# Embedding-pick stage of the DLRM tower: one-hot construction shared by two engines, id rows double-buffered, pad zeroing moved, order of the picked tables reversed

A Trainium2 kernel in raw Bass, reviewed for correctness before it was run.

## The reference

~~~python
import numpy as np
import jax
import jax.numpy as jnp
def _softmax(x, axis=-1):
    return jax.nn.softmax(x, axis=axis)
def _gelu(x):
    return jax.nn.gelu(x, approximate=True)
def _silu(x):
    return jax.nn.silu(x)
def _sigmoid(x):
    return jax.nn.sigmoid(x)
def _layernorm(x, axis=-1, eps=1e-05):
    m = jnp.mean(x, axis=axis, keepdims=True)
    v = jnp.var(x, axis=axis, keepdims=True)
    return (x - m) / jnp.sqrt(v + eps)
def _scatter_add(tgt, idx, src, axis=0):
    return tgt.at[idx].add(src)
def _segment_sum(src, seg, n):
    return jax.ops.segment_sum(src, seg, n)
kernel_name = 'mk_dlrm_tower_d1_rec_r8_4334e6'
def setup_inputs(seed: int=0):
    np.random.seed(seed)
    _w = jnp.asarray
    def _rec_inputs():
        import jax
        import jax.numpy as jnp
        _tk = jax.random.key(seed)
        dense_ctx = jax.random.normal(jax.random.fold_in(_tk, 190), (512, 16), jnp.float32)
        ids = jnp.stack([jax.random.randint(jax.random.fold_in(_tk, 200 + f), (512,), 0, v, jnp.int32) for f, v in enumerate([125000, 12500, 12500, 1250, 12500, 1000, 12500, 1250, 1250, 12500, 1000, 12500, 1000, 1250, 12500, 1250, 1250, 1250, 1250, 12500, 1250, 1250, 1250, 1000, 1000, 1000, 1250])], axis=1)
        tbl_0 = 0.05 * jax.random.normal(jax.random.fold_in(_tk, 500 + 0), (125000, 128), jnp.float32)
        tbl_1 = 0.05 * jax.random.normal(jax.random.fold_in(_tk, 500 + 1), (12500, 128), jnp.float32)
        tbl_2 = 0.05 * jax.random.normal(jax.random.fold_in(_tk, 500 + 2), (12500, 128), jnp.float32)
        tbl_3 = 0.05 * jax.random.normal(jax.random.fold_in(_tk, 500 + 3), (1250, 128), jnp.float32)
        tbl_4 = 0.05 * jax.random.normal(jax.random.fold_in(_tk, 500 + 4), (12500, 128), jnp.float32)
        tbl_5 = 0.05 * jax.random.normal(jax.random.fold_in(_tk, 500 + 5), (1000, 128), jnp.float32)
        tbl_6 = 0.05 * jax.random.normal(jax.random.fold_in(_tk, 500 + 6), (12500, 128), jnp.float32)
        tbl_7 = 0.05 * jax.random.normal(jax.random.fold_in(_tk, 500 + 7), (1250, 128), jnp.float32)
        tbl_8 = 0.05 * jax.random.normal(jax.random.fold_in(_tk, 500 + 8), (1250, 128), jnp.float32)
        tbl_9 = 0.05 * jax.random.normal(jax.random.fold_in(_tk, 500 + 9), (12500, 128), jnp.float32)
        tbl_10 = 0.05 * jax.random.normal(jax.random.fold_in(_tk, 500 + 10), (1000, 128), jnp.float32)
        tbl_11 = 0.05 * jax.random.normal(jax.random.fold_in(_tk, 500 + 11), (12500, 128), jnp.float32)
        tbl_12 = 0.05 * jax.random.normal(jax.random.fold_in(_tk, 500 + 12), (1000, 128), jnp.float32)
        tbl_13 = 0.05 * jax.random.normal(jax.random.fold_in(_tk, 500 + 13), (1250, 128), jnp.float32)
        tbl_14 = 0.05 * jax.random.normal(jax.random.fold_in(_tk, 500 + 14), (12500, 128), jnp.float32)
        tbl_15 = 0.05 * jax.random.normal(jax.random.fold_in(_tk, 500 + 15), (1250, 128), jnp.float32)
        tbl_16 = 0.05 * jax.random.normal(jax.random.fold_in(_tk, 500 + 16), (1250, 128), jnp.float32)
        tbl_17 = 0.05 * jax.random.normal(jax.random.fold_in(_tk, 500 + 17), (1250, 128), jnp.float32)
        tbl_18 = 0.05 * jax.random.normal(jax.random.fold_in(_tk, 500 + 18), (1250, 128), jnp.float32)
        tbl_19 = 0.05 * jax.random.normal(jax.random.fold_in(_tk, 500 + 19), (12500, 128), jnp.float32)
        tbl_20 = 0.05 * jax.random.normal(jax.random.fold_in(_tk, 500 + 20), (1250, 128), jnp.float32)
        tbl_21 = 0.05 * jax.random.normal(jax.random.fold_in(_tk, 500 + 21), (1250, 128), jnp.float32)
        tbl_22 = 0.05 * jax.random.normal(jax.random.fold_in(_tk, 500 + 22), (1250, 128), jnp.float32)
        tbl_23 = 0.05 * jax.random.normal(jax.random.fold_in(_tk, 500 + 23), (1000, 128), jnp.float32)
        tbl_24 = 0.05 * jax.random.normal(jax.random.fold_in(_tk, 500 + 24), (1000, 128), jnp.float32)
        tbl_25 = 0.05 * jax.random.normal(jax.random.fold_in(_tk, 500 + 25), (1000, 128), jnp.float32)
        tbl_26 = 0.05 * jax.random.normal(jax.random.fold_in(_tk, 500 + 26), (1250, 128), jnp.float32)
        _rk = jax.random.fold_in(_tk, 7)
        W_top1 = 0.0521996 * jax.random.normal(jax.random.fold_in(_tk, 801), (367, 512), jnp.float32)
        W_top2 = 0.0441942 * jax.random.normal(jax.random.fold_in(_tk, 802), (512, 256), jnp.float32)
        W_top3 = 0.0625 * jax.random.normal(jax.random.fold_in(_tk, 803), (256, 1), jnp.float32)
        b_top1 = jnp.zeros((512,), jnp.float32)
        b_top2 = jnp.zeros((256,), jnp.float32)
        return (dense_ctx, ids, tbl_0, tbl_1, tbl_2, tbl_3, tbl_4, tbl_5, tbl_6, tbl_7, tbl_8, tbl_9, tbl_10, tbl_11, tbl_12, tbl_13, tbl_14, tbl_15, tbl_16, tbl_17, tbl_18, tbl_19, tbl_20, tbl_21, tbl_22, tbl_23, tbl_24, tbl_25, tbl_26, W_top1, b_top1, W_top2, b_top2, W_top3)
    dense_ctx, ids, tbl_0, tbl_1, tbl_2, tbl_3, tbl_4, tbl_5, tbl_6, tbl_7, tbl_8, tbl_9, tbl_10, tbl_11, tbl_12, tbl_13, tbl_14, tbl_15, tbl_16, tbl_17, tbl_18, tbl_19, tbl_20, tbl_21, tbl_22, tbl_23, tbl_24, tbl_25, tbl_26, W_top1, b_top1, W_top2, b_top2, W_top3 = _rec_inputs()
    def _L0_rec_setup():
        import jax, jax.numpy as jnp
        import numpy as np
        NUM_FEATURES = 27
        EMBED_DIM = 128
        BATCH = 4096
        key = jax.random.key(seed)
        inputs = jax.random.normal(key, (BATCH, NUM_FEATURES, EMBED_DIM), dtype=jnp.float32)
        return {'inputs': inputs}
    _L0_rec_all = _L0_rec_setup()
    _L0_rec_in = {k: v for k, v in _L0_rec_all.items() if k in ()}
    del _L0_rec_all
    return {'dense_ctx': dense_ctx, 'ids': ids, 'tbl_0': tbl_0, 'tbl_1': tbl_1, 'tbl_2': tbl_2, 'tbl_3': tbl_3, 'tbl_4': tbl_4, 'tbl_5': tbl_5, 'tbl_6': tbl_6, 'tbl_7': tbl_7, 'tbl_8': tbl_8, 'tbl_9': tbl_9, 'tbl_10': tbl_10, 'tbl_11': tbl_11, 'tbl_12': tbl_12, 'tbl_13': tbl_13, 'tbl_14': tbl_14, 'tbl_15': tbl_15, 'tbl_16': tbl_16, 'tbl_17': tbl_17, 'tbl_18': tbl_18, 'tbl_19': tbl_19, 'tbl_20': tbl_20, 'tbl_21': tbl_21, 'tbl_22': tbl_22, 'tbl_23': tbl_23, 'tbl_24': tbl_24, 'tbl_25': tbl_25, 'tbl_26': tbl_26, 'W_top1': W_top1, 'b_top1': b_top1, 'W_top2': W_top2, 'b_top2': b_top2, 'W_top3': W_top3}
def reference(dense_ctx, ids, tbl_0, tbl_1, tbl_2, tbl_3, tbl_4, tbl_5, tbl_6, tbl_7, tbl_8, tbl_9, tbl_10, tbl_11, tbl_12, tbl_13, tbl_14, tbl_15, tbl_16, tbl_17, tbl_18, tbl_19, tbl_20, tbl_21, tbl_22, tbl_23, tbl_24, tbl_25, tbl_26, W_top1, b_top1, W_top2, b_top2, W_top3):
    import jax
    import jax.numpy as jnp
    def _L0_rec_ref(inputs):
        import jax, jax.numpy as jnp
        import numpy as np
        NUM_FEATURES = 27
        EMBED_DIM = 128
        BATCH = 4096
        interactions = jnp.einsum('bnd,bmd->bnm', inputs, inputs)
        n = inputs.shape[1]
        i, j = jnp.triu_indices(n, k=1)
        return interactions[:, i, j]
    e = jnp.stack([tbl_0[ids[:, 0]], tbl_1[ids[:, 1]], tbl_2[ids[:, 2]], tbl_3[ids[:, 3]], tbl_4[ids[:, 4]], tbl_5[ids[:, 5]], tbl_6[ids[:, 6]], tbl_7[ids[:, 7]], tbl_8[ids[:, 8]], tbl_9[ids[:, 9]], tbl_10[ids[:, 10]], tbl_11[ids[:, 11]], tbl_12[ids[:, 12]], tbl_13[ids[:, 13]], tbl_14[ids[:, 14]], tbl_15[ids[:, 15]], tbl_16[ids[:, 16]], tbl_17[ids[:, 17]], tbl_18[ids[:, 18]], tbl_19[ids[:, 19]], tbl_20[ids[:, 20]], tbl_21[ids[:, 21]], tbl_22[ids[:, 22]], tbl_23[ids[:, 23]], tbl_24[ids[:, 24]], tbl_25[ids[:, 25]], tbl_26[ids[:, 26]]], axis=1)
    z = _L0_rec_ref(e)
    z = z.reshape(z.shape[0], -1)
    h = jnp.concatenate([z, dense_ctx], axis=1)
    h = jnp.maximum(h @ W_top1 + b_top1, 0.0)
    h = jnp.maximum(h @ W_top2 + b_top2, 0.0)
    y = h @ W_top3
    return y
_drawn_inputs = setup_inputs
def setup_inputs(seed=0):
    import zlib
    import numpy as np
    out = dict(_drawn_inputs(seed))
    spreads = {'b_top1': (0.0, 0.1), 'b_top2': (0.0, 0.1)}
    factors = {}
    for name, (base, spread) in spreads.items():
        noise = np.random.default_rng([zlib.crc32(name.encode()), seed]).standard_normal(out[name].shape)
        drawn = base * np.exp(spread * noise) if base else spread * noise
        out[name] = jnp.asarray(drawn.astype(out[name].dtype))
    for name, factor in factors.items():
        out[name] = (out[name] * factor).astype(out[name].dtype)
    return out
~~~

## The kernel before

This version passed the check below.

~~~python
import concourse.bass as bass
from concourse import mybir
from contextlib import ExitStack
def dlrm_tower(nc, dense_rows, ids, picked_ids, gathered_tables, picked_tables,
               w1_chunks, b1_cols, w2, b2_cols, w3_cols, out):
    fp32 = mybir.dt.float32
    bf16 = mybir.dt.bfloat16
    fp16 = mybir.dt.float16
    i32 = mybir.dt.int32
    ALU = mybir.AluOpType
    ACT = mybir.ActivationFunctionType
    P = 128
    B, FG = ids.shape
    FP = picked_ids.shape[0]
    F = FG + FP
    D = gathered_tables[0].shape[1]
    T = B // P
    S = 4
    G = P // S
    Q = 32
    QUADS = [list(range(f, min(f + 4, FG))) for f in range(0, FG, 4)]
    NQ = len(QUADS)
    GB = 4
    GU = 2 * GB
    U = G // GU
    J = F - 1
    W = (J - TAIL) // 2
    DN = dense_rows.shape[0]
    BLOCK_ROWS = [W * W, W * W, W * W, J * TAIL]
    ROWS = BLOCK_ROWS[:3] + [BLOCK_ROWS[3] + DN]
    NC = len(ROWS)
    N1 = w2.shape[0] // P
    N2 = w2.shape[1] // P
    ORDER = [0, 2, 1, 3]
    V = 125
    CH = [t.shape[0] // V for t in picked_tables]
    CM = max(CH)
    BUFS = 2
    ctx = ExitStack()
    with ctx:
        def sb(name, shape, dt=fp32):
            return ctx.enter_context(nc.sbuf_tensor(name, shape, dt))
        def pb(name, shape, dt=fp32):
            return ctx.enter_context(nc.psum_tensor(name, shape, dt))
        def sem(name):
            return ctx.enter_context(nc.semaphore(name))
        ids_sb = sb("ids_sb", [P, T, FG], i32)
        pick_ids = sb("pick_ids", [V, FP, B], i32)
        pick_half = sb("pick_half", [V, 2, B], fp16)
        row_int = sb("row_int", [V, 2, CM], i32)
        row_no = sb("row_no", [V, 2, CM])
        table = sb("table", [V, 2, CM, D])
        parts = sb("parts", [V, BUFS, 2, CM, D], mybir.dt.float32r)
        hot = sb("hot", [V, BUFS, CM, B], mybir.dt.float32r)
        ident = sb("ident", [P, P])
        rows = sb("rows", [P, 2, FG, D])
        ET = sb("ET", [P, T, G, S, Q])
        gram = sb("gram", [P, 2, J, G])
        zT = sb("zT", [P, T, NC, P])
        w1_sb = sb("w1_sb", [P, NC, N1 * P])
        w2_sb = sb("w2_sb", [P, N1, N2 * P])
        w3_sb = sb("w3_sb", [P, N2])
        b1_sb = sb("b1_sb", [P, N1])
        b2_sb = sb("b2_sb", [P, N2])
        h1 = sb("h1", [P, N1, P])
        h2 = sb("h2", [P, N2, P])
        y_sb = sb("y_sb", [1, B])
        psT = pb("psT", [P, 2, 4, P])
        psG = pb("psG", [P, 2, 2, 512])
        psH = pb("psH", [P, 2, 4, P])
        psY = psH[0:1, 0, 3, :]
        def h1_psum(t, n):
            return psG[:, n // 2, n % 2, 0:P] if t == T - 1 else psH[:, n // 2, n % 2, :]
        psP = psG[:, :, 0, :]
        blocks = nc.dram_tensor("pair_blocks", (T, 2, P, W * G), fp32, kind="Internal").ap()
        tail = nc.dram_tensor("pair_tail", (T, P, TAIL * G), fp32, kind="Internal").ap()
        ids_in = sem("ids_in")
        ident_zero = sem("ident_zero")
        ident_ready = sem("ident_ready")
        pad_zero = sem("pad_zero")
        gram_zero = sem("gram_zero")
        w1_in = sem("w1_in")
        w2_in = sem("w2_in")
        small_in = sem("small_in")
        dense_in = sem("dense_in")
        gathered = [[sem(f"gathered_{t}_{q}") for q in range(NQ)] for t in range(T)]
        pick_ids_in = [sem(f"pick_ids_in_{k}") for k in range(FP)]
        row_int_ready = sem("row_int_ready")
        row_no_ready = sem("row_no_ready")
        table_in = [sem(f"table_in_{k}") for k in range(FP)]
        half_ready = sem("half_ready")
        hot_ready = sem("hot_ready")
        high_ready = sem("high_ready")
        rest_ready = sem("rest_ready")
        middle_ready = sem("middle_ready")
        low_ready = sem("low_ready")
        filled = sem("filled")
        picked = sem("picked")
        picked_out = sem("picked_out")
        et_dve = sem("et_dve")
        et_act = sem("et_act")
        multiplied = sem("multiplied")
        gram_dve = sem("gram_dve")
        gram_act = sem("gram_act")
        blocks_out = [sem(f"blocks_out_{t}") for t in range(T)]
        tail_out = [sem(f"tail_out_{t}") for t in range(T)]
        chunk_in = [[sem(f"chunk_in_{t}_{c}") for c in range(NC)] for t in range(T)]
        l1_done = sem("l1_done")
        l2_done = sem("l2_done")
        l3_done = sem("l3_done")
        h1_dve = sem("h1_dve")
        h1_act = sem("h1_act")
        h2_dve = sem("h2_dve")
        h2_act = sem("h2_act")
        y_ready = sem("y_ready")
        out_done = sem("out_done")
        BY_DVE = [n >= NQ and n % 2 == 0 for n in range(T * NQ)]
        def wait_copied(eng, n):
            if sum(BY_DVE[:n]):
                eng.wait_ge(et_dve, sum(BY_DVE[:n]))
            if n - sum(BY_DVE[:n]):
                eng.wait_ge(et_act, n - sum(BY_DVE[:n]))
        def quad_views(n):
            fs = QUADS[n % NQ]
            return (ET[:, n // NQ, :, :, fs[0]:fs[-1] + 1],
                    psT[:, n % 2, 0:len(fs), :].rearrange("d f (s g) -> d g s f", s=S))
        def unit_views(m, s):
            t, u = divmod(m, U)
            src = psG[Q * s:Q * s + J, m % 2, :, 0:GB * S * J].rearrange(
                "i b (g c) -> i b g c", c=S * J)[:, :, :, J * s:J * (s + 1)]
            dst = gram[Q * s:Q * s + J, t % 2, :, GU * u:GU * (u + 1)].rearrange("i j (b g) -> i b g j", g=GB)
            return dst, src
        steps = []
        for t in range(T):
            for u in range(U):
                steps.append(("unit", U * t + u))
                if t < T - 1 and u >= 1:
                    steps.append(("quad", NQ * (t + 1) + u - 1))
            if t < T - 1:
                rest = [("quad", NQ * (t + 1) + q) for q in range(U - 1, NQ)]
                layers = [("layer1", t - 1), ("layer2", t - 1), ("layer3", t - 1)] if t >= 1 else []
                for x in range(max(len(rest), len(layers))):
                    steps += layers[x:x + 1] + rest[x:x + 1]
        steps += [("layer1", T - 2), ("layer2", T - 2), ("chunk", 0), ("chunk", 1), ("layer3", T - 2),
                  ("chunk", 2), ("chunk", 3), ("relu1", T - 1), ("layer2", T - 1), ("layer3", T - 1)]
        block = ctx.enter_context(nc.Block())
        @block.sync
        def _(sp):
            sp.dma_start(ids_sb[:, :, :], ids.rearrange("(t p) f -> p t f", p=P)).then_inc(ids_in, 16)
            for k in range(FP):
                if k >= 1:
                    sp.dma_start(pick_ids[:, k, :], picked_ids[k].partition_broadcast(V)).then_inc(pick_ids_in[k], 16)
                if k >= 2:
                    sp.wait_ge(low_ready, k - 1)
                sp.dma_start(table[:, k % 2, 0:CH[k], :],
                             picked_tables[k].rearrange("(p c) d -> p c d", c=CH[k])).then_inc(table_in[k], 16)
            sp.dma_start(w1_sb[:, :, :], w1_chunks).then_inc(w1_in, 16)
            sp.dma_start(zT[BLOCK_ROWS[3]:ROWS[3], :, 3, :],
                         dense_rows.rearrange("k (t p) -> k t p", p=P)).then_inc(dense_in, 16)
            sp.dma_start(w2_sb[:, :, :], w2.rearrange("(k p) n -> p k n", p=P)).then_inc(w2_in, 16)
            sp.dma_start(b1_sb[:, :], b1_cols).then_inc(small_in, 16)
            sp.dma_start(b2_sb[:, :], b2_cols).then_inc(small_in, 16)
            sp.dma_start(w3_sb[:, :], w3_cols).then_inc(small_in, 16)
            def read_rows(t, c, block, i0, ni, w):
                src = block.rearrange("(s i) (j g) -> s i j g", s=S, g=G)[:, i0:i0 + ni, :, :].rearrange(
                    "s i j g -> (i j) s g")
                sp.dma_start(zT[0:ni * w, t, c, :].rearrange("r (s g) -> r s g", s=S), src
                             ).then_inc(chunk_in[t][c], 16)
            for t in range(T):
                sp.wait_ge(gram_dve, U * (t + 1))
                sp.wait_ge(gram_act, U * (t + 1))
                sp.dma_start(blocks[t].rearrange("b p c -> p b c"),
                             gram[:, t % 2, 0:2 * W, :].rearrange("p (b j) g -> p b (j g)", b=2)
                             ).then_inc(blocks_out[t], 16)
                sp.dma_start(tail[t], gram[:, t % 2, 2 * W:J, :].rearrange("p j g -> p (j g)")
                             ).then_inc(tail_out[t], 16)
                sp.wait_ge(blocks_out[t], 16)
                read_rows(t, 0, blocks[t, 0], 0, W, W)
                read_rows(t, 1, blocks[t, 1], 0, W, W)
                read_rows(t, 2, blocks[t, 1], W, W, W)
                sp.wait_ge(tail_out[t], 16)
                read_rows(t, 3, tail[t], 0, J, TAIL)
            sp.wait_ge(y_ready, T)
            sp.dma_start(out.rearrange("b o -> o b"), y_sb[:, :]).then_inc(out_done, 16)
            sp.wait_ge(out_done, 16)
        @block.gpsimd
        def _(pool):
            pool.memset(ident[:, :], 0.0).then_inc(ident_zero, 1)
            pool.wait_ge(ident_zero, 1)
            pool.affine_select(out=ident[:, :], in_=ident[:, :], compare_op=ALU.not_equal, fill=1.0, base=0,
                               pattern=[[-1, P]], channel_multiplier=1).then_inc(ident_ready, 1)
            pool.iota(row_int[:, 0, :], pattern=[[1, CM]], base=0, channel_multiplier=min(CH)).then_inc(row_int_ready, 1)
            pool.iota(row_int[:, 1, :], pattern=[[1, CM]], base=0, channel_multiplier=max(CH)).then_inc(row_int_ready, 1)
            pool.wait_ge(ids_in, 16)
            for t in range(T):
                if t >= 2:
                    pool.wait_ge(filled, NQ * (t - 1))
                for q in range(NQ):
                    for f in QUADS[q]:
                        pool.indirect_dma_start(
                            out=rows[:, t % 2, f, :], out_offset=None, in_=gathered_tables[f],
                            in_offset=bass.IndirectOffsetOnAxis(ap=ids_sb[:, t, f:f + 1], axis=0),
                        ).then_inc(gathered[t][q], 16)
        @block.tensor
        def _(pe):
            def transposes(n):
                t, q = divmod(n, NQ)
                pe.wait_ge(gathered[t][q], 16 * len(QUADS[q]))
                if n >= 2:
                    wait_copied(pe, n - 1)
                for x, f in enumerate(QUADS[q]):
                    last = pe.transpose(psT[:, n % 2, x, :], rows[:, t % 2, f, :], ident[:, :])
                last.then_inc(filled, 1)
            def pick(k):
                if k >= 2:
                    pe.wait_ge(picked_out, k - 1)
                for x, ready in enumerate((high_ready, low_ready)):
                    pe.wait_ge(ready, k + 1)
                    for c in range(CH[k]):
                        if x == 0:
                            pe.wait_ge(hot_ready, sum(CH[:k]) + c + 1)
                        last = pe.matmul(psP[:, k % 2, :], parts[:, k % BUFS, x, c, :], hot[:, k % BUFS, c, :],
                                         start=x == 0 and c == 0, stop=x == 1 and c == CH[k] - 1)
                last.then_inc(picked, 1)
            def product_unit(m):
                t, u = divmod(m, U)
                if u == 0:
                    wait_copied(pe, NQ * (t + 1))
                if m == 0:
                    pe.wait_ge(picked_out, FP)
                if m >= 2:
                    pe.wait_ge(gram_dve, m - 1)
                    pe.wait_ge(gram_act, m - 1)
                for x in range(GU):
                    group = ET[:, t, GU * u + x, :, :]
                    stationary = group.rearrange("d s f -> d (s f)")[:, 0:Q * (S - 1) + J]
                    o = psG[0:Q * (S - 1) + J, m % 2, x // GB, S * J * (x % GB):S * J * (x % GB + 1)]
                    last = pe.matmul(o, stationary, group[:, :, 1:F], start=True, stop=True)
                last.then_inc(multiplied, 1)
            def layer1(t):
                for c in range(NC):
                    pe.wait_ge(chunk_in[t][c], 16)
                if t == 0:
                    pe.wait_ge(w1_in, 16)
                    pe.wait_ge(dense_in, 16)
                else:
                    pe.wait_ge(y_ready, t)
                    pe.wait_ge(h2_act, t)
                for n in range(N1):
                    for c in range(NC):
                        last = pe.matmul(psH[:, n // 2, n % 2, :], w1_sb[0:ROWS[c], c, P * n:P * (n + 1)],
                                         zT[0:ROWS[c], t, c, :], start=c == 0, stop=c == NC - 1)
                    if n % 2 == 1:
                        last.then_inc(l1_done, 1)
            def last_layer1(c):
                if c == 0:
                    pe.wait_ge(gram_dve, U * T)
                    pe.wait_ge(gram_act, U * T)
                pe.wait_ge(chunk_in[T - 1][c], 16)
                for n in ORDER:
                    last = pe.matmul(psG[:, n // 2, n % 2, 0:P], w1_sb[0:ROWS[c], c, P * n:P * (n + 1)],
                                     zT[0:ROWS[c], T - 1, c, :], start=c == 0, stop=c == NC - 1)
                    if c == NC - 1:
                        last.then_inc(l1_done, 1)
            def layer2(t):
                if t == 0:
                    pe.wait_ge(w2_in, 16)
                if t < T - 1:
                    pe.wait_ge(h1_dve, 2 * (t + 1))
                    pe.wait_ge(h1_act, 2 * (t + 1))
                for k in ORDER:
                    pe.wait_ge(h1_dve if k < 2 else h1_act, 2 * t + 1 + k % 2)
                    for n in range(N2):
                        last = pe.matmul(psH[:, n, 2, :], w2_sb[:, k, P * n:P * (n + 1)], h1[:, k, :],
                                         start=k == ORDER[0], stop=k == ORDER[-1])
                        if k == ORDER[-1]:
                            last.then_inc(l2_done, 1)
            def layer3(t):
                if t == 0:
                    pe.wait_ge(small_in, 48)
                pe.wait_ge(h2_dve, t + 1)
                pe.wait_ge(h2_act, t + 1)
                for k in range(N2):
                    last = pe.matmul(psY, w3_sb[:, k:k + 1], h2[:, k, :], start=k == 0, stop=k == N2 - 1)
                last.then_inc(l3_done, 1)
            pe.wait_ge(ident_ready, 1)
            for x in range(max(FP, NQ)):
                if x < FP:
                    pick(x)
                if x < NQ:
                    transposes(x)
            pe.wait_ge(pad_zero, T)
            for step, x in steps:
                if step == "unit":
                    product_unit(x)
                elif step == "quad":
                    transposes(x)
                elif step == "layer1":
                    layer1(x)
                elif step == "layer2":
                    layer2(x)
                elif step == "layer3":
                    layer3(x)
                elif step == "chunk":
                    last_layer1(x)
        @block.vector
        def _(dve):
            def quad_copy(n):
                if BY_DVE[n]:
                    dve.wait_ge(filled, n + 1)
                    dve.tensor_copy(*quad_views(n)).then_inc(et_dve, 1)
            def halve(k):
                dve.wait_ge(pick_ids_in[k], 16)
                dve.tensor_copy(pick_half[:, k % 2, :], pick_ids[:, k, :]).then_inc(half_ready, 1)
                dve.wait_ge(half_ready, k + 1)
            def make_hot(k, chunks):
                for c in chunks:
                    no = row_no[:, int(CH[k] != min(CH)), c:c + 1]
                    dve.tensor_scalar(hot[:, k % BUFS, c, :], pick_ids[:, k, :], no, None, ALU.is_equal
                                      ).then_inc(hot_ready, 1)
            def split_rest(k):
                pass
            def split_low(k):
                dve.wait_ge(high_ready, k + 1)
                dve.tensor_tensor(parts[:, k % BUFS, 1, 0:CH[k], :], table[:, k % 2, 0:CH[k], :],
                                  parts[:, k % BUFS, 0, 0:CH[k], :], ALU.subtract).then_inc(low_ready, 1)
            def unit_copies(m):
                if m // U >= 2:
                    dve.wait_ge(blocks_out[m // U - 2], 16)
                    dve.wait_ge(tail_out[m // U - 2], 16)
                dve.wait_ge(multiplied, m + 1)
                dve.tensor_copy(*unit_views(m, 0))
                dve.tensor_copy(*unit_views(m, 1)).then_inc(gram_dve, 1)
            def relu1(t):
                for n in range(2):
                    dve.wait_ge(l1_done, 2 * t + 1 + (2 * n if t == T - 1 else 0))
                    dve.tensor_scalar(h1[:, n, :], h1_psum(t, n), b1_sb[:, n:n + 1], 0.0, ALU.add, ALU.max
                                      ).then_inc(h1_dve, 1)
            def relu2(t):
                dve.wait_ge(l2_done, N2 * t + 1)
                dve.tensor_scalar(h2[:, 0, :], psH[:, 0, 2, :], b2_sb[:, 0:1], 0.0, ALU.add, ALU.max
                                  ).then_inc(h2_dve, 1)
            def take_y(t):
                dve.wait_ge(l3_done, t + 1)
                dve.tensor_copy(y_sb[:, P * t:P * (t + 1)], psY).then_inc(y_ready, 1)
            dve.memset(gram[:, :, :, :].rearrange("p b j g -> p (b j g)"), 0.0).then_inc(gram_zero, 1)
            dve.wait_ge(gram_zero, 1)
            dve.wait_ge(row_int_ready, 2)
            dve.tensor_copy(row_no[:, :, :], row_int[:, :, :]).then_inc(row_no_ready, 1)
            dve.wait_ge(row_no_ready, 1)
            for k in range(FP):
                halve(k)
                if k >= BUFS:
                    dve.wait_ge(picked, k - BUFS + 1)
                make_hot(k, range(CH[k] // 2))
                split_rest(k)
                make_hot(k, range(CH[k] // 2, CH[k]))
                split_low(k)
                if 1 <= k <= T:
                    dve.memset(ET[:, k - 1, :, :, F:Q].rearrange("d g s f -> d (g s) f"), 0.0).then_inc(pad_zero, 1)
            dve.wait_ge(small_in, 48)
            for step, x in steps:
                if step == "unit":
                    unit_copies(x)
                elif step == "quad":
                    quad_copy(x)
                elif step in ("layer1", "relu1"):
                    relu1(x)
                elif step == "layer2":
                    relu2(x)
                elif step == "layer3":
                    take_y(x)
        @block.scalar
        def _(act):
            def quad_copy(n):
                if not BY_DVE[n]:
                    act.wait_ge(filled, n + 1)
                    act.copy(*quad_views(n)).then_inc(et_act, 1)
            def pick_copy(k):
                act.wait_ge(picked, k + 1)
                act.copy(ET[:, :, :, :, FG + k], psP[:, k % 2, :].rearrange("d (t s g) -> d t g s", t=T, s=S)
                         ).then_inc(picked_out, 1)
            def split(k):
                whole = table[:, k % 2, 0:CH[k], :]
                act.wait_ge(table_in[k], 16)
                if k >= BUFS:
                    act.wait_ge(picked, k - BUFS + 1)
                act.copy(parts[:, k % BUFS, 0, 0:CH[k], :], whole).then_inc(high_ready, 1)
            def unit_copies(m):
                if m // U >= 2:
                    act.wait_ge(blocks_out[m // U - 2], 16)
                    act.wait_ge(tail_out[m // U - 2], 16)
                act.wait_ge(multiplied, m + 1)
                act.copy(*unit_views(m, 2))
                act.copy(*unit_views(m, 3)).then_inc(gram_act, 1)
            def relu1(t):
                for n in range(2, 4):
                    act.wait_ge(l1_done, 2 * t + 2 + (2 * (n - 2) if t == T - 1 else 0))
                    act.activation(h1[:, n, :], h1_psum(t, n), ACT.Relu, bias=b1_sb[:, n:n + 1]).then_inc(h1_act, 1)
            def relu2(t):
                act.wait_ge(l2_done, N2 * (t + 1))
                act.activation(h2[:, 1, :], psH[:, 1, 2, :], ACT.Relu, bias=b2_sb[:, 1:2]).then_inc(h2_act, 1)
            act.dma_start(pick_ids[:, 0, :], picked_ids[0].partition_broadcast(V)).then_inc(pick_ids_in[0], 16)
            split(0)
            for x in range(max(FP, NQ)):
                if x + 1 < FP:
                    split(x + 1)
                if x < FP:
                    pick_copy(x)
                if x < NQ:
                    quad_copy(x)
            act.wait_ge(small_in, 48)
            act.wait_ge(gram_zero, 1)
            for step, x in steps:
                if step == "unit":
                    unit_copies(x)
                elif step == "quad":
                    quad_copy(x)
                elif step in ("layer1", "relu1"):
                    relu1(x)
                elif step == "layer2":
                    relu2(x)
def feature_order(sizes, picked):
    by_size = sorted(range(len(sizes)), key=lambda f: (-sizes[f], f))
    gather, pick = by_size[:-picked], by_size[-picked:]
    return gather, pick
def chunk_rows(features, n_dense):
    n = len(features)
    w = (n - 1 - TAIL) // 2
    def pair(i, j):
        a, b = sorted((features[i], features[j]))
        return a * n - a * (a + 1) // 2 + b - a - 1 if i < j else -1
    chunks = [[pair(i, j) for i in range(w) for j in range(1, w + 1)],
              [pair(i, j) for i in range(w) for j in range(w + 1, 2 * w + 1)],
              [pair(i, j) for i in range(w, 2 * w) for j in range(w + 1, 2 * w + 1)],
              [pair(i, j) for i in range(n - 1) for j in range(n - TAIL, n)]]
    chunks[3] += [n * (n - 1) // 2 + x for x in range(n_dense)]
    return [c + [-1] * (128 - len(c)) for c in chunks]
PICKED = 7
TAIL = 4
def kernel(**inputs):
    import numpy as np
    import concourse.bacc as bacc
    from concourse.bass_utils import run_bass_kernel_spmd
    def columns(v):
        return np.ascontiguousarray(np.asarray(v).reshape(-1, 128).T)
    ids = np.asarray(inputs["ids"])
    n_dense = inputs["dense_ctx"].shape[1]
    gather, pick = feature_order([inputs[f"tbl_{f}"].shape[0] for f in range(ids.shape[1])], PICKED)
    w1 = np.asarray(inputs["W_top1"])
    w1_chunks = np.zeros((128, 4, w1.shape[1]), w1.dtype)
    for c, chunk in enumerate(chunk_rows(gather + pick, n_dense)):
        for p, row in enumerate(chunk):
            if row >= 0:
                w1_chunks[p, c] = w1[row]
    arrays = {
        "in_dense": np.ascontiguousarray(np.asarray(inputs["dense_ctx"]).T),
        "in_ids": np.ascontiguousarray(ids[:, gather]),
        "in_picked_ids": np.ascontiguousarray(ids[:, pick].T),
        "in_w1": w1_chunks,
        "in_b1": columns(inputs["b_top1"]),
        "in_w2": np.ascontiguousarray(inputs["W_top2"]),
        "in_b2": columns(inputs["b_top2"]),
        "in_w3": columns(inputs["W_top3"]),
    }
    for f in gather + pick:
        arrays[f"in_tbl_{f}"] = np.ascontiguousarray(inputs[f"tbl_{f}"])
    nc = bacc.Bacc("TRN2", target_bir_lowering=False, num_devices=1)
    aps = {name: nc.dram_tensor(name, a.shape, mybir.dt.from_np(a.dtype), kind="ExternalInput").ap()
           for name, a in arrays.items()}
    out = nc.dram_tensor("out_y", (ids.shape[0], 1), mybir.dt.float32, kind="ExternalOutput").ap()
    dlrm_tower(nc, aps["in_dense"], aps["in_ids"], aps["in_picked_ids"],
               [aps[f"in_tbl_{f}"] for f in gather], [aps[f"in_tbl_{f}"] for f in pick],
               aps["in_w1"], aps["in_b1"], aps["in_w2"], aps["in_b2"], aps["in_w3"], out)
    r = run_bass_kernel_spmd(nc, [arrays], core_ids=[0])
    return r.results[0]["out_y"]
~~~

## The change

The change lightens VectorE in the phase that picks the seven smallest tables by one-hot matmuls. ScalarE now builds the last one-hot chunk of each table as Relu(1 - |row - id|). ScalarE also zeroes the pad columns of `ET` by copying from the still-zero `gram`. The unused half-precision ids are dropped, `pick_ids` shrinks to two slots, and the 1250-row table moves to the end, so the pipeline starts on the smaller tables.

~~~diff
--- before.py
+++ after.py
@@ -3,10 +3,9 @@
 from contextlib import ExitStack
 def dlrm_tower(nc, dense_rows, ids, picked_ids, gathered_tables, picked_tables,
                w1_chunks, b1_cols, w2, b2_cols, w3_cols, out):
     fp32 = mybir.dt.float32
-    bf16 = mybir.dt.bfloat16
-    fp16 = mybir.dt.float16
+    fp32r = mybir.dt.float32r
     i32 = mybir.dt.int32
     ALU = mybir.AluOpType
     ACT = mybir.ActivationFunctionType
     P = 128
@@ -34,9 +33,8 @@
     ORDER = [0, 2, 1, 3]
     V = 125
     CH = [t.shape[0] // V for t in picked_tables]
     CM = max(CH)
-    BUFS = 2
     ctx = ExitStack()
     with ctx:
         def sb(name, shape, dt=fp32):
             return ctx.enter_context(nc.sbuf_tensor(name, shape, dt))
@@ -44,15 +42,14 @@
             return ctx.enter_context(nc.psum_tensor(name, shape, dt))
         def sem(name):
             return ctx.enter_context(nc.semaphore(name))
         ids_sb = sb("ids_sb", [P, T, FG], i32)
-        pick_ids = sb("pick_ids", [V, FP, B], i32)
-        pick_half = sb("pick_half", [V, 2, B], fp16)
+        pick_ids = sb("pick_ids", [V, 2, B], i32)
         row_int = sb("row_int", [V, 2, CM], i32)
         row_no = sb("row_no", [V, 2, CM])
         table = sb("table", [V, 2, CM, D])
-        parts = sb("parts", [V, BUFS, 2, CM, D], mybir.dt.float32r)
-        hot = sb("hot", [V, BUFS, CM, B], mybir.dt.float32r)
+        parts = sb("parts", [V, 2, 2, CM, D], fp32r)
+        hot = sb("hot", [V, 2, CM, B], fp32r)
         ident = sb("ident", [P, P])
         rows = sb("rows", [P, 2, FG, D])
         ET = sb("ET", [P, T, G, S, Q])
         gram = sb("gram", [P, 2, J, G])
@@ -87,13 +84,12 @@
         pick_ids_in = [sem(f"pick_ids_in_{k}") for k in range(FP)]
         row_int_ready = sem("row_int_ready")
         row_no_ready = sem("row_no_ready")
         table_in = [sem(f"table_in_{k}") for k in range(FP)]
-        half_ready = sem("half_ready")
+        distance_ready = sem("distance_ready")
+        last_hot_ready = sem("last_hot_ready")
         hot_ready = sem("hot_ready")
         high_ready = sem("high_ready")
-        rest_ready = sem("rest_ready")
-        middle_ready = sem("middle_ready")
         low_ready = sem("low_ready")
         filled = sem("filled")
         picked = sem("picked")
         picked_out = sem("picked_out")
@@ -113,8 +109,10 @@
         h2_dve = sem("h2_dve")
         h2_act = sem("h2_act")
         y_ready = sem("y_ready")
         out_done = sem("out_done")
+        def row_number(k, c):
+            return row_no[:, int(CH[k] != min(CH)), c:c + 1]
         BY_DVE = [n >= NQ and n % 2 == 0 for n in range(T * NQ)]
         def wait_copied(eng, n):
             if sum(BY_DVE[:n]):
                 eng.wait_ge(et_dve, sum(BY_DVE[:n]))
@@ -147,10 +145,13 @@
         @block.sync
         def _(sp):
             sp.dma_start(ids_sb[:, :, :], ids.rearrange("(t p) f -> p t f", p=P)).then_inc(ids_in, 16)
             for k in range(FP):
+                if k >= 2:
+                    sp.wait_ge(hot_ready, sum(CH[:k - 1]) - (k - 1))
+                    sp.wait_ge(last_hot_ready, k - 1)
                 if k >= 1:
-                    sp.dma_start(pick_ids[:, k, :], picked_ids[k].partition_broadcast(V)).then_inc(pick_ids_in[k], 16)
+                    sp.dma_start(pick_ids[:, k % 2, :], picked_ids[k].partition_broadcast(V)).then_inc(pick_ids_in[k], 16)
                 if k >= 2:
                     sp.wait_ge(low_ready, k - 1)
                 sp.dma_start(table[:, k % 2, 0:CH[k], :],
                              picked_tables[k].rearrange("(p c) d -> p c d", c=CH[k])).then_inc(table_in[k], 16)
@@ -217,10 +218,13 @@
                 for x, ready in enumerate((high_ready, low_ready)):
                     pe.wait_ge(ready, k + 1)
                     for c in range(CH[k]):
                         if x == 0:
-                            pe.wait_ge(hot_ready, sum(CH[:k]) + c + 1)
-                        last = pe.matmul(psP[:, k % 2, :], parts[:, k % BUFS, x, c, :], hot[:, k % BUFS, c, :],
+                            if c < CH[k] - 1:
+                                pe.wait_ge(hot_ready, sum(CH[:k]) - k + c + 1)
+                            else:
+                                pe.wait_ge(last_hot_ready, k + 1)
+                        last = pe.matmul(psP[:, k % 2, :], parts[:, k % 2, x, c, :], hot[:, k % 2, c, :],
                                          start=x == 0 and c == 0, stop=x == 1 and c == CH[k] - 1)
                 last.then_inc(picked, 1)
             def product_unit(m):
                 t, u = divmod(m, U)
@@ -308,23 +312,19 @@
             def quad_copy(n):
                 if BY_DVE[n]:
                     dve.wait_ge(filled, n + 1)
                     dve.tensor_copy(*quad_views(n)).then_inc(et_dve, 1)
-            def halve(k):
+            def make_hot(k):
                 dve.wait_ge(pick_ids_in[k], 16)
-                dve.tensor_copy(pick_half[:, k % 2, :], pick_ids[:, k, :]).then_inc(half_ready, 1)
-                dve.wait_ge(half_ready, k + 1)
-            def make_hot(k, chunks):
-                for c in chunks:
-                    no = row_no[:, int(CH[k] != min(CH)), c:c + 1]
-                    dve.tensor_scalar(hot[:, k % BUFS, c, :], pick_ids[:, k, :], no, None, ALU.is_equal
+                if k >= 2:
+                    dve.wait_ge(picked, k - 1)
+                for c in range(CH[k] - 1):
+                    dve.tensor_scalar(hot[:, k % 2, c, :], pick_ids[:, k % 2, :], row_number(k, c), None, ALU.is_equal
                                       ).then_inc(hot_ready, 1)
-            def split_rest(k):
-                pass
             def split_low(k):
                 dve.wait_ge(high_ready, k + 1)
-                dve.tensor_tensor(parts[:, k % BUFS, 1, 0:CH[k], :], table[:, k % 2, 0:CH[k], :],
-                                  parts[:, k % BUFS, 0, 0:CH[k], :], ALU.subtract).then_inc(low_ready, 1)
+                dve.tensor_tensor(parts[:, k % 2, 1, 0:CH[k], :], table[:, k % 2, 0:CH[k], :],
+                                  parts[:, k % 2, 0, 0:CH[k], :], ALU.subtract).then_inc(low_ready, 1)
             def unit_copies(m):
                 if m // U >= 2:
                     dve.wait_ge(blocks_out[m // U - 2], 16)
                     dve.wait_ge(tail_out[m // U - 2], 16)
@@ -343,22 +343,14 @@
             def take_y(t):
                 dve.wait_ge(l3_done, t + 1)
                 dve.tensor_copy(y_sb[:, P * t:P * (t + 1)], psY).then_inc(y_ready, 1)
             dve.memset(gram[:, :, :, :].rearrange("p b j g -> p (b j g)"), 0.0).then_inc(gram_zero, 1)
-            dve.wait_ge(gram_zero, 1)
             dve.wait_ge(row_int_ready, 2)
             dve.tensor_copy(row_no[:, :, :], row_int[:, :, :]).then_inc(row_no_ready, 1)
             dve.wait_ge(row_no_ready, 1)
             for k in range(FP):
-                halve(k)
-                if k >= BUFS:
-                    dve.wait_ge(picked, k - BUFS + 1)
-                make_hot(k, range(CH[k] // 2))
-                split_rest(k)
-                make_hot(k, range(CH[k] // 2, CH[k]))
+                make_hot(k)
                 split_low(k)
-                if 1 <= k <= T:
-                    dve.memset(ET[:, k - 1, :, :, F:Q].rearrange("d g s f -> d (g s) f"), 0.0).then_inc(pad_zero, 1)
             dve.wait_ge(small_in, 48)
             for step, x in steps:
                 if step == "unit":
                     unit_copies(x)
@@ -379,14 +371,26 @@
             def pick_copy(k):
                 act.wait_ge(picked, k + 1)
                 act.copy(ET[:, :, :, :, FG + k], psP[:, k % 2, :].rearrange("d (t s g) -> d t g s", t=T, s=S)
                          ).then_inc(picked_out, 1)
-            def split(k):
-                whole = table[:, k % 2, 0:CH[k], :]
+            def split_high(k):
                 act.wait_ge(table_in[k], 16)
-                if k >= BUFS:
-                    act.wait_ge(picked, k - BUFS + 1)
-                act.copy(parts[:, k % BUFS, 0, 0:CH[k], :], whole).then_inc(high_ready, 1)
+                if k >= 2:
+                    act.wait_ge(picked, k - 1)
+                act.copy(parts[:, k % 2, 0, 0:CH[k], :], table[:, k % 2, 0:CH[k], :]).then_inc(high_ready, 1)
+            def make_last_hot(k):
+                columns = hot[:, k % 2, CH[k] - 1, :]
+                act.wait_ge(pick_ids_in[k], 16)
+                act.activation(columns, pick_ids[:, k % 2, :], ACT.Abs, bias=row_number(k, CH[k] - 1),
+                               scale=-1.0).then_inc(distance_ready, 1)
+                act.wait_ge(distance_ready, k + 1)
+                act.activation(columns, columns, ACT.Relu, bias=1.0, scale=-1.0
+                               ).then_inc(last_hot_ready, 1)
+            def zero_pads(t):
+                act.wait_ge(gram_zero, 1)
+                act.copy(ET[:, t, :, :, F:Q].rearrange("d g s f -> d (g s) f"),
+                         gram[:, 0, 0:S * (Q - F), :].rearrange("d f g -> d (f g)").rearrange(
+                             "d (x f) -> d x f", f=Q - F)).then_inc(pad_zero, 1)
             def unit_copies(m):
                 if m // U >= 2:
                     act.wait_ge(blocks_out[m // U - 2], 16)
                     act.wait_ge(tail_out[m // U - 2], 16)
@@ -400,16 +404,21 @@
             def relu2(t):
                 act.wait_ge(l2_done, N2 * (t + 1))
                 act.activation(h2[:, 1, :], psH[:, 1, 2, :], ACT.Relu, bias=b2_sb[:, 1:2]).then_inc(h2_act, 1)
             act.dma_start(pick_ids[:, 0, :], picked_ids[0].partition_broadcast(V)).then_inc(pick_ids_in[0], 16)
-            split(0)
+            act.wait_ge(row_no_ready, 1)
+            split_high(0)
+            make_last_hot(0)
             for x in range(max(FP, NQ)):
                 if x + 1 < FP:
-                    split(x + 1)
+                    split_high(x + 1)
+                    make_last_hot(x + 1)
                 if x < FP:
                     pick_copy(x)
                 if x < NQ:
                     quad_copy(x)
+                if x < T:
+                    zero_pads(x)
             act.wait_ge(small_in, 48)
             act.wait_ge(gram_zero, 1)
             for step, x in steps:
                 if step == "unit":
@@ -422,9 +431,9 @@
                     relu2(x)
 def feature_order(sizes, picked):
     by_size = sorted(range(len(sizes)), key=lambda f: (-sizes[f], f))
     gather, pick = by_size[:-picked], by_size[-picked:]
-    return gather, pick
+    return gather, pick[::-1]
 def chunk_rows(features, n_dense):
     n = len(features)
     w = (n - 1 - TAIL) // 2
     def pair(i, j):
~~~

## The check

The check is the build for the chip, then a run in the instruction-level simulator with its race detector on. The run must end, and the outputs must be finite and agree with the reference within bounds. The ways it can end:

A. it passes
B. a data race: two accesses to the same memory (SBUF, PSUM or DRAM) that nothing orders, a PSUM bank conflict among them
C. a semaphore race: a wait that different increments can meet, or an increment or clear that is not ordered with a wait and can change what the wait sees
D. deadlock or hang: instructions wait on each other for ever, whether the build finds the cycle, the simulator stops, or the run times out
E. NaN or inf turns up in an output or on the way
F. wrong values: finite, but they differ from the reference by more than the check allows
G. a read of memory that was never written or still holds another tile's data, or an access out of bounds
H. the build refuses the kernel: no space, an operand or instruction that the hardware rules do not allow, or a check of the builder such as low-precision accumulation
I. the chip stops the program with an error

## The review, before the run

Sizes: FG=20, FP=7, T=4, NQ=5. With `pick[::-1]`, CH becomes [8,8,8,8,8,8,10].

**`pick_ids`, two slots.** The load for k overwrites slot k-2, which VectorE and ScalarE both read. SP waits `hot_ready >= sum(CH[:k-1]) - (k-1)`: 7 at k=2 and 35 at k=6, exactly all VectorE chunks of tables 0..k-2. It also waits `last_hot_ready >= k-1`. That increment sits on the Relu, which follows the Abs through `distance_ready`, so the Abs read is finished. Slot 0 is loaded first by ScalarE's own DMA, and arrival semaphores are separate per k.

**`hot`.** VectorE writes chunks 0..CH-2 and ScalarE writes chunk CH-1, which are disjoint. Reuse on VectorE follows `dve.wait_ge(picked, k - 1)`. Reuse on ScalarE follows the same wait inside `split_high(k)`, called just before `make_last_hot(k)`. At k=6 VectorE rewrites chunk 7, which ScalarE wrote at k=4; `picked >= 5` orders this through the matmuls.

**TensorE counts.** Each table adds CH-1 to `hot_ready`, so `sum(CH[:k]) - k + c + 1` names exactly chunk c. The last chunk waits `last_hot_ready >= k+1`. Each semaphore has one incrementing engine.

**`parts` and `table`.** `parts` reuse follows `picked >= k-1` on both writers. `table` reuse follows `low_ready >= k-1`, which itself comes after the high split. These agree with the earlier scheme.

**`gram` as the zero source.** `zero_pads` waits `gram_zero`. The source is 20 rows of 32, or 640 zeros, reshaped to 128 by 5. The target `(g s) f` is also 128 by 5, and its g and s strides merge. No unit copy can overwrite the source early: TensorE waits `pad_zero >= 4` before any product unit, and unit copies wait `multiplied`.

**Removed `dve.wait_ge(gram_zero, 1)`.** VectorE's later writes to `gram` are still ordered after its memset along gram_zero, ScalarE, pad_zero, TensorE, multiplied, VectorE. SP's reads of the untouched gap rows inherit that order.

**`ET` pads.** The loop has seven trips and `if x < T` gives four pad copies, so `pad_zero` reaches 4. Columns 27..31 of every t are written before the stationary operand reads them.

**Deadlock.** ScalarE trip x needs `picked >= x` before the split for x+1, satisfied by pick(x-1). Pick(x) needs `picked_out >= x-1` from trip x-2. SP's load k needs only work on table k-2. VectorE's `split_low(k)` needs `split_high(k)`, issued in trip k-1 after `pick_copy(k-2)`. No cycle appears. `row_no_ready` depends only on Pool's early iotas.

**Numerics.** Ids are below 1250, exact in fp32. The distance is 0 or at least 1, and rounding it into fp32r cannot bring a nonzero distance below 1. Relu(1 - d) is therefore exactly 1 or 0. The Trainium skill's "ScalarE: Activation LUTs" page gives the order as func(scale*in + bias), which makes the first activation |row - id|. It also says relu, copy and abs appear in every table set, so no set switching follows.

**Layout.** The reversed list is used consistently for ids, tables and `chunk_rows`. Pair indices are sorted inside `pair`. `row_number` selects multiplier 8 or 10 by CH.

**Names and space.** No use of `BUFS`, `fp16`, `half_ready`, `split_rest` or `halve` remains. SBUF use falls: `pick_ids` drops from 14336 to 4096 bytes per partition and `pick_half` is gone. PSUM use and its waits are untouched.

**Least trust.** The pair of activations in `make_last_hot` is the newest ground for the builder: an int32 input, an in-place fp32r operand, and the immediate `bias=1.0`. Writing fp32r from ScalarE was already done by the high split, and reading fp32r on VectorE by the low split. The page above allows bias as an immediate or a per-partition operand. Nothing shown forbids these operands.

A 87%, B 3%, C 1%, D 2%, E 0.5%, F 2%, G 0.5%, H 3.5%, I 0.5%.

Forecast: A.

## The result

The version passed the check.

## An earlier try

An earlier version of this change failed with a data race:

~~~text
RaceCondition: Single-core race (core 0)
WRITE(distance) without proper synchronization with prior op READ(distance) which is Activation instruction #4, but this WRITE is only synchronized with Activation instructions through #3.
Prior Instruction I-1236 : ACT Activation wait:S[distance_ready]>=1 out=[dt.float32r@hot_set+3584:[[10240, 125], [1, 512]]] in=[dt.float32@distance_set:[[512, 125], [1, 512]], 1, -1, 0] func=ActivationFunctionType.Relu  update:S[last_hot_ready]++1
Current Instruction I-1240 : ACT Activation wait:S[pick_ids_in_1]>=16 out=[dt.float32@distance_set:[[512, 125], [1, 512]]] in=[dt.int32@pick_ids_set+512:[[1024, 125], [1, 512]], dt.float32@row_no_set+7:[[20, 125], [1, 1]], -1, 0] func=ActivationFunctionType.Abs  update:S[distance_ready]++1
~~~

From that version to this one:

~~~diff
--- before.py
+++ after.py
@@ -48,7 +48,6 @@
         row_no = sb("row_no", [V, 2, CM])
         table = sb("table", [V, 2, CM, D])
         parts = sb("parts", [V, 2, 2, CM, D], fp32r)
-        distance = sb("distance", [V, B])
         hot = sb("hot", [V, 2, CM, B], fp32r)
         ident = sb("ident", [P, P])
         rows = sb("rows", [P, 2, FG, D])
@@ -379,11 +378,12 @@
                     act.wait_ge(picked, k - 1)
                 act.copy(parts[:, k % 2, 0, 0:CH[k], :], table[:, k % 2, 0:CH[k], :]).then_inc(high_ready, 1)
             def make_last_hot(k):
+                columns = hot[:, k % 2, CH[k] - 1, :]
                 act.wait_ge(pick_ids_in[k], 16)
-                act.activation(distance[:, :], pick_ids[:, k % 2, :], ACT.Abs, bias=row_number(k, CH[k] - 1),
+                act.activation(columns, pick_ids[:, k % 2, :], ACT.Abs, bias=row_number(k, CH[k] - 1),
                                scale=-1.0).then_inc(distance_ready, 1)
                 act.wait_ge(distance_ready, k + 1)
-                act.activation(hot[:, k % 2, CH[k] - 1, :], distance[:, :], ACT.Relu, bias=1.0, scale=-1.0
+                act.activation(columns, columns, ACT.Relu, bias=1.0, scale=-1.0
                                ).then_inc(last_hot_ready, 1)
             def zero_pads(t):
                 act.wait_ge(gram_zero, 1)
~~~

## Why

The version passed, and an earlier try of the same change failed with a data race. That pair settles the most delicate place, `make_last_hot`.

**The intermediate of the last one-hot chunk.** The earlier try kept |row - id| in one buffer, `distance` of `[V, B]`, for all seven tables.

The report names two ScalarE instructions. The prior one is the Relu reading `distance` and writing `hot_set+3584`. Since 3584 is 7 × 512, that is slot 0, chunk 7, and it waits `distance_ready]>=1`, so it is trip k=0. The current one is the Abs that reads `pick_ids_set+512` and waits `pick_ids_in_1`, so it is k=1.

The Abs of k=1 overwrote `distance`, and the tool found ScalarE's order known only "through #3", one short of the Relu. ScalarE waited for the Abs through `distance_ready`. Nothing on that path waited for the Relu's read before the next trip's Abs. Program order on the same engine did not satisfy the detector.

In the passing version `columns = hot[:, k % 2, CH[k] - 1, :]` holds both values. The Abs of k=1 now writes slot 1, which the Relu of k=0 does not touch.

Slot reuse comes at k-2, and a full chain covers it:
- the Relu of k-2 raises `last_hot_ready` to k-1;
- TensorE waits that value before the last chunk's matmul;
- the final matmul of pick k-2 raises `picked` to k-1;
- ScalarE executes `act.wait_ge(picked, k - 1)` in `split_high(k)`, directly before `make_last_hot(k)`.

Within a trip, `act.wait_ge(distance_ready, k + 1)` orders the Abs before the in-place Relu. ScalarE also waits for the same value of `picked` one trip earlier, in `pick_copy(k - 2)`, so the wait in `split_high(k)` is not the chain's only link on ScalarE.

**Two slots of `pick_ids`.** Both VectorE and ScalarE read a slot. With CH = [8,8,8,8,8,8,10], SP's wait `sum(CH[:k - 1]) - (k - 1)` is 7 at k=2 and 35 at k=6, all of VectorE's chunks for tables 0 to k-2. `sp.wait_ge(last_hot_ready, k - 1)` covers ScalarE. Dropping that line would leave the DMA unordered against the Abs (not run).

**Split chunk counters.** Each table adds CH-1 to `hot_ready` and one to `last_hot_ready`. TensorE waits `sum(CH[:k]) - k + c + 1`. Keeping the old form without `- k` would ask for 57 at the last such chunk of k=6 (48 + 8 + 1, against 51 increments in all), so the wait would never be met (not run).

**`gram` as a source of zeros.** The direct wait on `gram_zero` left VectorE, but the order remains. The memset raises `gram_zero`, `zero_pads` waits for it, TensorE waits `pad_zero` 4, and every unit copy waits `multiplied`. The same chain keeps unit copies from overwriting the zeros before they are read. Four of the seven loop trips satisfy `if x < T`, which gives exactly 4.

**Numbers.** The distance is 0 or at least 1, so Relu(1 - d) gives 1 or 0. The Abs result now rounds into fp32r, where the earlier try held it in fp32. The pass shows this stays within bounds.

**Not settled.** The earlier report names one race and says nothing about the rest of that try. No run isolates the pad move, the reversed table order or the counter change, and no timing is shown.

## On a chip

The pass does not show how the chip's Abs and Relu tables and its fp32r rounding treat these distances, nor how the schedule behaves at real speed. The Trainium skill's ScalarE: Activation LUTs page gives relu and abs a budget of 1 ULP and places both in every set, which makes trouble unlikely, but no chip run is shown.

## The review in hindsight

The forecast was right. The deciding step was in the `hot` paragraph: "Reuse on ScalarE follows the same wait inside `split_high(k)`, called just before `make_last_hot(k)`." With the `distance_ready` wait it found between Abs and Relu, that closes every reuse on ScalarE of the buffer holding the intermediate. The earlier try failed where this reuse had no such order.

One limit lies under "Least trust". It picked the right function, but for operand legality: int32 input, in-place fp32r, immediate bias. The shown failure was of another kind: nothing ordered the next trip's Abs after the previous Relu's read of the buffer it overwrites. The review gave ScalarE's own reuse of `hot` one sentence. The link from `last_hot_ready` through the matmul to `picked`, which makes the wait cover the Relu as well as the matmul's read, has to be put together from that sentence, the one on k=6 and the TensorE counts.

## What to carry to other kernels

When a two-step computation on one engine passes through a scratch buffer, check the next trip's first write against this trip's last read, as well as the write-to-read wait inside the trip. The race detector flagged that overwrite although both instructions were on ScalarE. Placing the intermediate in a destination that is already double-buffered and guarded by the consumer's semaphore let the same computation pass.
